# Schedule for forming the output-projection weight pieces in the attention phase

A Trainium2 kernel in raw Bass, reviewed for correctness before it was run.

## The reference

~~~python
import numpy as np
import jax
import jax.numpy as jnp
def _softmax(x, axis=-1):
    return jax.nn.softmax(x, axis=axis)
def _gelu(x):
    return jax.nn.gelu(x, approximate=True)
def _silu(x):
    return jax.nn.silu(x)
def _sigmoid(x):
    return jax.nn.sigmoid(x)
def _layernorm(x, axis=-1, eps=1e-05):
    m = jnp.mean(x, axis=axis, keepdims=True)
    v = jnp.var(x, axis=axis, keepdims=True)
    return (x - m) / jnp.sqrt(v + eps)
def _scatter_add(tgt, idx, src, axis=0):
    return tgt.at[idx].add(src)
def _segment_sum(src, seg, n):
    return jax.ops.segment_sum(src, seg, n)
kernel_name = 'mk_decoder_postln_d1_seqx_r4_2cb7d6'
def setup_inputs(seed: int=0):
    np.random.seed(seed)
    _w = jnp.asarray
    def _rec_inputs():
        import jax
        import jax.numpy as jnp
        _rk = jax.random.key(seed)
        x = -0.000125 + 0.9999 * jax.random.normal(jax.random.fold_in(_rk, 1), (2, 512, 512), jnp.float32)
        _lenS = 512 - jax.random.randint(jax.random.fold_in(_rk, 7), (2,), 0, max(1, 512 // 4) + 1, jnp.int32)
        _lenS2 = 1024 - jax.random.randint(jax.random.fold_in(_rk, 8), (2,), 0, max(1, 1024 // 4) + 1, jnp.int32)
        _ctx_2048P = jax.random.normal(jax.random.fold_in(_rk, 11), (2, 16, 512), jnp.float32)
        _ctx_2048c = jax.random.dirichlet(jax.random.fold_in(_rk, 511), 0.3 * jnp.ones((16,), jnp.float32), (2, 1024))
        _ctx_2048t = jnp.einsum('bsk,bkd->bsd', _ctx_2048c, _ctx_2048P)
        _ctx_2048t = _ctx_2048t * jax.lax.rsqrt(jnp.mean(jnp.square(_ctx_2048t)) + 1e-12) * 0.953939
        ctx_2048 = 0.00139358 + 0.999369 * (_ctx_2048t + 0.3 * jax.random.normal(jax.random.fold_in(_rk, 611), (2, 1024, 512), jnp.float32))
        return (x, ctx_2048)
    x, ctx_2048 = _rec_inputs()
    def _L0_attn_setup():
        import jax, jax.numpy as jnp
        import numpy as np
        BLOCK = 32
        NUM_HEADS = 16
        HEAD_DIM = 128
        FP4_GRID = jnp.array([0.0, 0.5, 1.0, 1.5, 2.0, 3.0, 4.0, 6.0], dtype=jnp.float32)
        def quantize_to_mxfp4(w, block_size=BLOCK):
            D, F = w.shape
            blocks = w.reshape(D // block_size, block_size, F)
            amax = jnp.max(jnp.abs(blocks), axis=1)
            e = jnp.floor(jnp.log2(jnp.maximum(amax, 1e-12) / 6.0))
            scale = jnp.exp2(e)
            v = blocks / scale[:, None, :]
            idx = jnp.argmin(jnp.abs(jnp.abs(v)[..., None] - FP4_GRID), axis=-1)
            codes = jnp.sign(v) * FP4_GRID[idx]
            return (codes.reshape(D, F).astype(jnp.float32), scale.astype(jnp.float32))
        def _mxfp4_matmul(x, codes, scales, block_size=BLOCK):
            w = codes * jnp.repeat(scales, block_size, axis=0)
            return x @ w
        key = jax.random.key(seed)
        ks = jax.random.split(key, 9)
        B, S, D = (2, 512, 512)
        feat = NUM_HEADS * HEAD_DIM
        x = jax.random.normal(ks[0], (B, S, D), dtype=jnp.float32)
        def make_w(k, din, dout):
            w = jax.random.normal(k, (din, dout), dtype=jnp.float32) * (1.0 / np.sqrt(din))
            return quantize_to_mxfp4(w, BLOCK)
        wq_codes, wq_scales = make_w(ks[1], D, feat)
        wk_codes, wk_scales = make_w(ks[2], D, feat)
        wv_codes, wv_scales = make_w(ks[3], D, feat)
        wo_codes, wo_scales = make_w(ks[4], feat, D)
        bq = jnp.zeros((feat,), jnp.float32)
        bk = jnp.zeros((feat,), jnp.float32)
        bv = jnp.zeros((feat,), jnp.float32)
        bo = jnp.zeros((D,), jnp.float32)
        return {'x': x, 'wq_codes': wq_codes, 'wq_scales': wq_scales, 'bq': bq, 'wk_codes': wk_codes, 'wk_scales': wk_scales, 'bk': bk, 'wv_codes': wv_codes, 'wv_scales': wv_scales, 'bv': bv, 'wo_codes': wo_codes, 'wo_scales': wo_scales, 'bo': bo}
    _L0_attn_all = _L0_attn_setup()
    _L0_attn_in = {k: v for k, v in _L0_attn_all.items() if k in ('wq_codes', 'wq_scales', 'bq', 'wk_codes', 'wk_scales', 'bk', 'wv_codes', 'wv_scales', 'bv', 'wo_codes', 'wo_scales', 'bo')}
    del _L0_attn_all
    def _L0_xattn_setup():
        import jax, jax.numpy as jnp
        import numpy as np
        key = jax.random.key(seed)
        k = jax.random.split(key, 6)
        B, S, D, NKV = (4, 1024, 512, 64)
        inv = D ** (-0.5)
        return {'x': jax.random.normal(k[0], (B, S, D), jnp.float32), 'W_qkv': jax.random.normal(k[1], (3 * D, D), jnp.float32) * inv, 'W_o': jax.random.normal(k[2], (D, D), jnp.float32) * inv, 'beta_q': jnp.array(1.0, jnp.float32), 'beta_k': jnp.array(1.0, jnp.float32), 'gate': jnp.array(0.0, jnp.float32), 'log_tau': jnp.array(0.0, jnp.float32), 'K_mem': jax.random.normal(k[3], (B, NKV, D), jnp.float32), 'V_mem': jax.random.normal(k[4], (B, NKV, D), jnp.float32), 'clip_k': 54}
    _L0_xattn_all = _L0_xattn_setup()
    _L0_xattn_in = {k: v for k, v in _L0_xattn_all.items() if k in ('W_qkv', 'W_o', 'beta_q', 'beta_k', 'gate', 'log_tau')}
    del _L0_xattn_all
    def _L0_ffn_setup():
        import jax, jax.numpy as jnp
        import numpy as np
        HIDDEN = 512
        INTER = 2048
        BATCH, LOCAL_SEQ = (2, 1024)
        key = jax.random.key(seed)
        k1, k2, k3 = jax.random.split(key, 3)
        h_shard = jax.random.normal(k1, (BATCH, LOCAL_SEQ, HIDDEN), dtype=jnp.float32)
        w_gate_up = jax.random.normal(k2, (2 * INTER, HIDDEN), dtype=jnp.float32) * 0.02
        w_down = jax.random.normal(k3, (HIDDEN, INTER), dtype=jnp.float32) * 0.02
        return {'h_shard': h_shard, 'w_gate_up': w_gate_up, 'w_down': w_down}
    _L0_ffn_all = _L0_ffn_setup()
    _L0_ffn_in = {k: v for k, v in _L0_ffn_all.items() if k in ('w_gate_up', 'w_down')}
    del _L0_ffn_all
    return {'x': x, 'ctx_2048': ctx_2048, 'L0_attn_wq_codes': _L0_attn_in['wq_codes'], 'L0_attn_wq_scales': _L0_attn_in['wq_scales'], 'L0_attn_bq': _L0_attn_in['bq'], 'L0_attn_wk_codes': _L0_attn_in['wk_codes'], 'L0_attn_wk_scales': _L0_attn_in['wk_scales'], 'L0_attn_bk': _L0_attn_in['bk'], 'L0_attn_wv_codes': _L0_attn_in['wv_codes'], 'L0_attn_wv_scales': _L0_attn_in['wv_scales'], 'L0_attn_bv': _L0_attn_in['bv'], 'L0_attn_wo_codes': _L0_attn_in['wo_codes'], 'L0_attn_wo_scales': _L0_attn_in['wo_scales'], 'L0_attn_bo': _L0_attn_in['bo'], 'L0_xattn_W_qkv': _L0_xattn_in['W_qkv'], 'L0_xattn_W_o': _L0_xattn_in['W_o'], 'L0_xattn_beta_q': _L0_xattn_in['beta_q'], 'L0_xattn_beta_k': _L0_xattn_in['beta_k'], 'L0_xattn_gate': _L0_xattn_in['gate'], 'L0_xattn_log_tau': _L0_xattn_in['log_tau'], 'L0_ffn_w_gate_up': _L0_ffn_in['w_gate_up'], 'L0_ffn_w_down': _L0_ffn_in['w_down']}
def reference(x, ctx_2048, L0_attn_wq_codes, L0_attn_wq_scales, L0_attn_bq, L0_attn_wk_codes, L0_attn_wk_scales, L0_attn_bk, L0_attn_wv_codes, L0_attn_wv_scales, L0_attn_bv, L0_attn_wo_codes, L0_attn_wo_scales, L0_attn_bo, L0_xattn_W_qkv, L0_xattn_W_o, L0_xattn_beta_q, L0_xattn_beta_k, L0_xattn_gate, L0_xattn_log_tau, L0_ffn_w_gate_up, L0_ffn_w_down):
    import jax
    import jax.numpy as jnp
    def _L0_attn_ref(x, wq_codes, wq_scales, bq, wk_codes, wk_scales, bk, wv_codes, wv_scales, bv, wo_codes, wo_scales, bo):
        import jax, jax.numpy as jnp
        import numpy as np
        BLOCK = 32
        NUM_HEADS = 16
        HEAD_DIM = 128
        FP4_GRID = jnp.array([0.0, 0.5, 1.0, 1.5, 2.0, 3.0, 4.0, 6.0], dtype=jnp.float32)
        def quantize_to_mxfp4(w, block_size=BLOCK):
            D, F = w.shape
            blocks = w.reshape(D // block_size, block_size, F)
            amax = jnp.max(jnp.abs(blocks), axis=1)
            e = jnp.floor(jnp.log2(jnp.maximum(amax, 1e-12) / 6.0))
            scale = jnp.exp2(e)
            v = blocks / scale[:, None, :]
            idx = jnp.argmin(jnp.abs(jnp.abs(v)[..., None] - FP4_GRID), axis=-1)
            codes = jnp.sign(v) * FP4_GRID[idx]
            return (codes.reshape(D, F).astype(jnp.float32), scale.astype(jnp.float32))
        def _mxfp4_matmul(x, codes, scales, block_size=BLOCK):
            w = codes * jnp.repeat(scales, block_size, axis=0)
            return x @ w
        B, S, D = x.shape
        q = _mxfp4_matmul(x, wq_codes, wq_scales) + bq
        k = _mxfp4_matmul(x, wk_codes, wk_scales) + bk
        v = _mxfp4_matmul(x, wv_codes, wv_scales) + bv
        q = q.reshape(B, S, NUM_HEADS, HEAD_DIM)
        k = k.reshape(B, S, NUM_HEADS, HEAD_DIM)
        v = v.reshape(B, S, NUM_HEADS, HEAD_DIM)
        scores = jnp.einsum('bqhd,bkhd->bhqk', q, k) / jnp.sqrt(jnp.float32(HEAD_DIM))
        attn = jax.nn.softmax(scores, axis=-1)
        out = jnp.einsum('bhqk,bkhd->bqhd', attn, v).reshape(B, S, NUM_HEADS * HEAD_DIM)
        return _mxfp4_matmul(out, wo_codes, wo_scales) + bo
    def _L0_xattn_ref(x, W_qkv, W_o, beta_q, beta_k, gate, log_tau, K_mem, V_mem, clip_k):
        import jax, jax.numpy as jnp
        import numpy as np
        D = x.shape[-1]
        scale = D ** (-0.5)
        qkv = x @ W_qkv.T
        Q = qkv[..., :D]
        alpha = jax.nn.sigmoid(gate)
        tau = jnp.exp(log_tau)
        coef = (alpha * beta_q + (1.0 - alpha) * beta_k) * scale * tau
        scores = coef * jnp.einsum('bsd,bnd->bsn', Q, K_mem)
        scores = scores - jnp.max(scores, axis=-1, keepdims=True)
        thr = jax.lax.top_k(scores, clip_k)[0][..., -1:]
        scores = jnp.where(scores < thr, -jnp.inf, scores)
        att = jax.nn.softmax(scores, axis=-1)
        out = jnp.einsum('bsn,bnd->bsd', att, V_mem)
        return out @ W_o.T
    def _L0_ffn_ref(h_shard, w_gate_up, w_down):
        import jax, jax.numpy as jnp
        import numpy as np
        HIDDEN = 512
        INTER = 2048
        BATCH, LOCAL_SEQ = (2, 1024)
        batch, local_seq, hidden = h_shard.shape
        gate_up = jnp.einsum('bsh,oh->bso', h_shard, w_gate_up)
        gate, up = jnp.split(gate_up, 2, axis=-1)
        h = jax.nn.silu(gate) * up
        out = jnp.einsum('bsi,hi->bsh', h, w_down)
        return out
    x = _layernorm(x + _L0_attn_ref(x, L0_attn_wq_codes, L0_attn_wq_scales, L0_attn_bq, L0_attn_wk_codes, L0_attn_wk_scales, L0_attn_bk, L0_attn_wv_codes, L0_attn_wv_scales, L0_attn_bv, L0_attn_wo_codes, L0_attn_wo_scales, L0_attn_bo), axis=-1)
    x = _layernorm(x + _L0_xattn_ref(x, L0_xattn_W_qkv, L0_xattn_W_o, L0_xattn_beta_q, L0_xattn_beta_k, L0_xattn_gate, L0_xattn_log_tau, ctx_2048, ctx_2048, 54), axis=-1)
    x = _layernorm(x + _L0_ffn_ref(x, L0_ffn_w_gate_up, L0_ffn_w_down), axis=-1)
    return x
_drawn_inputs = setup_inputs
def setup_inputs(seed=0):
    import zlib
    import numpy as np
    out = dict(_drawn_inputs(seed))
    spreads = {'L0_attn_bq': (0.0, 0.8),
     'L0_attn_bk': (0.0, 0.8),
     'L0_attn_bv': (0.0, 0.1),
     'L0_attn_bo': (0.0, 0.1)}
    factors = {'L0_attn_wq_scales': 2.869, 'L0_attn_wk_scales': 2.863}
    for name, (base, spread) in spreads.items():
        noise = np.random.default_rng([zlib.crc32(name.encode()), seed]).standard_normal(out[name].shape)
        drawn = base * np.exp(spread * noise) if base else spread * noise
        out[name] = jnp.asarray(drawn.astype(out[name].dtype))
    for name, factor in factors.items():
        out[name] = (out[name] * factor).astype(out[name].dtype)
    return out
~~~

## The kernel before

This version passed the check below.

Parts that the change does not touch are left out, as marked.

~~~python
from contextlib import ExitStack, nullcontext
import concourse.bass as bass
from concourse import mybir
F32 = mybir.dt.float32
F32R = mybir.dt.float32r
BF16 = mybir.dt.bfloat16
I32 = mybir.dt.int32
ALU = mybir.AluOpType
ACT = mybir.ActivationFunctionType
AX = mybir.AxisListType.X
ALLAXES = mybir.AxisListType.XYZWC
NB, S, D = 2, 512, 512
NH, HD = 16, 128
SC = float(HD) ** -0.5
NK = 1024
TOPK = 54
NM = 16
WARM = 18
EPS = 1e-5
NJ = 32
HB = [(2 * p + i, b) for p in range(6) for b in range(2) for i in range(2)]
HB += [(12 + i, b) for b in range(2) for i in range(4)]
WJ = []
for _j, (_h, _b) in enumerate(HB):
    WJ.append(WJ[_j - 2] if _j >= 2 and HB[_j - 2][0] == _h else _j)
AVEND = {(_h // 4, _b): _j for _j, (_h, _b) in enumerate(HB)}
class Sig:
    def __init__(self, sem, step=1):
        self.sem, self.step, self.n, self.value, self.known = sem, step, 0, {}, False
    def up(self, key=0):
        self.n += self.step
        self.value[key] = self.n
        return self.sem, self.step
    def at(self, key=0):
        return self.sem, self.value[key] if self.known else 0
    def settle(self):
        self.n, self.known = 0, True
class Chain:
    def __init__(self, sem, keys):
        self.sem, self.value = sem, {key: n + 1 for n, key in enumerate(keys)}
    def up(self, key):
        return self.sem, 1
    def at(self, key):
        return self.sem, self.value[key]
    def before(self, key):
        return self.sem, self.value[key] - 1
class Waits:
    def __init__(self, engine):
        self.engine, self.reached = engine, {}
    def wait_ge(self, sem, value):
        if self.reached.get(id(sem), 0) < value:
            self.reached[id(sem)] = value
            self.engine.wait_ge(sem, value)
class Count:
    def _one(self, *args, **kw):
        return self
    def If_ne(self, *args):
        return nullcontext()
    matmul = transpose = activation = tensor_tensor = tensor_scalar = scalar_tensor_tensor = _one
    tensor_reduce = tensor_copy = reciprocal = max = match_replace = bn_stats = bn_aggr = _one
    memset = affine_select = dma_start = load = then_inc = wait_ge = alloc_register = _one
class Search:
    def __init__(self):
        self.ready, self.done, self.live = set(), set(), {0: [0, 0], 1: [1, 0]}
        self.order = self._order()
    def _order(self):
        made = []
        while self.live:
            for z in sorted(self.live):
                n, s = self.live[z]
                if n not in self.ready:
                    continue
                made.append((n, s))
                self.live[z][1] += 1
                if s == 15:
                    self.done.add(n)
                    self.live[z] = [n + 2, 0]
                    if n + 2 > 7:
                        del self.live[z]
                    continue
                yield made
                made = []
        yield made
    def run(self, k):
        return [x for _ in range(k) for x in next(self.order, [])]
    def alone(self, n):
        z = n % 2
        if n in self.done:
            return []
        assert self.live[z][0] == n
        out = [(n, s) for s in range(self.live[z][1], 16)]
        self.done.add(n)
        self.live[z] = [n + 2, 0]
        if n + 2 > 7:
            del self.live[z]
        return out
    def until(self, n):
        out = []
        while n not in self.done:
            out += next(self.order, [])
        return out
def o_tile(i):
    j, qt = divmod(i, 4)
    return (j // 2 - 1, 2 * (j % 2) + qt - 2) if qt >= 2 and j >= 2 else None
def v_tile(i):
    j, qt = divmod(i, 4)
    u = j % 8
    if qt < 2:
        return None
    if u < 2 and j >= 8:
        return j // 8, 1, 2 * u + qt - 2
    if j < 2:
        return 0, 1, 2 * j + qt - 2
    if u >= 6 and j < 24:
        return j // 8 + 1, 0, 2 * (u - 6) + qt - 2
    return None
OPIECES = {0: 0, 3: 2, 8: 4, 11: 6, 16: 8, 19: 10, 24: 12, 26: 14}
def pieces_at(i):
    j, qt = divmod(i, 4)
    out = []
    if j % 8 in (4, 5) and qt < 2 and j < 24:
        out.append(("v", j // 8 + 1, 2 * (j % 8 - 4) + qt))
    if qt in (1, 2) and j + 3 < NJ and WJ[j + 3] == j + 3:
        out.append(("qk", j + 3, qt - 1))
    if qt >= 2 and j in OPIECES:
        out.append(("o", OPIECES[j] + qt - 2, 0))
    return out
LASTPIECE = [piece for i in range(4 * NJ) for piece in pieces_at(i)][-1]
def low_key(piece):
    return ("o", piece[1] // 2) if piece[0] == "o" else piece[:2]
def low_size(key):
    return 4 if key[0] == "v" else 2
def low_plan():
    queue = [(-1, ("v", 0, kt)) for kt in range(4)]
    looks, totals, col, seen, full = {}, {}, {}, {}, []
    for i in range(-1, 4 * NJ):
        if i >= 0:
            for item in list(full):
                if item[0] < i:
                    full.remove(item)
                    totals.setdefault(i, []).append(item[1])
        for _ in range(2):
            if queue and queue[0][0] < max(i, 0):
                piece = queue.pop(0)[1]
                key = low_key(piece)
                col.setdefault(key, len(col))
                looks.setdefault(i, []).append(piece)
                seen.setdefault(key, []).append(piece)
                if len(seen[key]) == low_size(key):
                    full.append((max(i, 0), key))
        if i >= 2:
            queue += [(i, piece) for piece in pieces_at(i - 2)]
    return looks, totals, col, seen
LOOKS, TOTALS, LOWCOL, LOWPIECES = low_plan()
KEYAT = {c: key for key, c in LOWCOL.items()}
def ring_plan():
    bank = {}
    def take(*key):
        bank[key] = 4 + (len(bank) + 1) % 4
    take("qk", 0, 0)
    take("qk", 0, 1)
    take("v", 0, 0, 3)
    for i in range(4 * NJ):
        j, qt = divmod(i, 4)
        if qt < 2 and j + 1 < NJ:
            take("qk", j + 1, qt)
        if qt == 0 and j > 0:
            take("av", j - 1)
        if o_tile(i):
            for h in range(2):
                take("o", *o_tile(i), h)
        if v_tile(i):
            take("v", *v_tile(i))
        if i == 4:
            take("factor")
        if i == 114:
            take("borow")
        if j == 30 and qt in (1, 2):
            take("x2t", 2 * qt - 2)
            take("x2t", 2 * qt - 1)
        if i in (123, 124):
            take("qx", 2 * (i - 123))
            take("qx", 2 * (i - 123) + 1)
        if i in (125, 126):
            take("xs", i - 125, 0)
            take("xs", i - 125, 1)
    take("av", NJ - 1)
    for tt in range(4):
        for h in range(2):
            take("o", NJ // 2 - 1, tt, h)
    return bank
BANK = ring_plan()
def row_writers(r):
    b, tt = divmod(r, 4)
    qs = [2 * p + b for p in range(6)]
    out = ["bo1"] + [(q, h) for q in qs for h in range(2)]
    if b == 0 and tt < 2:
        out += [(12, 0), (12, 1), (13, 0), (13, 1), "bo2"]
    elif b == 0:
        out += [(12, 0), (12, 1), "bo2", (13, 0), (13, 1)]
    else:
        out += ["bo2", (14, 0), (14, 1), (15, 0), (15, 1)]
    return out + ["ln1", "cross", "ln2", "ffn", "ln3"]
def scaled_by_act(q, tt, h):
    return h == 1 and (q < 15 or tt >= 2)
def decoder_layer(nc, xT, xn, wq, sq, wk, sk, wv, sv, wo, so, bqk, bv, bo,
                  xwq, xwo, ctxT, ctxn, scal, wg, wu, wd, rq, rk, out):
    with ExitStack() as top:
        P = [top.enter_context(nc.psum_tensor(f"p{i}", [128, 512], F32)) for i in range(8)]
        def sbt(ctx, name, shape, dt=F32):
            return ctx.enter_context(nc.sbuf_tensor(name, shape, dt))
        acc = sbt(top, "acc", [128, 8, 512])
        ident = sbt(top, "ident", [128, 128])
        bqk_t = sbt(top, "bqk_t", [128, 32])
        nms = sbt(top, "nms", [128, 4])
        rs = sbt(top, "rs", [128, 8])
        ri = sbt(top, "ri", [128, 16])
        dm = sbt(top, "dm", [128, 1])
        eps_t = sbt(top, "eps_t", [128, 1])
        sc_t = sbt(top, "sc_t", [128, 4])
        cf = sbt(top, "cf", [128, 8])
        st6 = sbt(top, "st6", [128, 8, 6])
        mv = sbt(top, "mv", [128, 8, 2])
        sd = sbt(top, "sd", [128, 8])
        rstd = sbt(top, "rstd", [128, 8])
        m8 = sbt(top, "m8", [128, 2, 8])
        nmx = sbt(top, "nmx", [128, 8])
        ones = sbt(top, "ones", [128, 1])
        mag = sbt(top, "mag", [128, 4, 4])
        flag = sbt(top, "flag", [1, 32])
        ssc = sbt(top, "ssc", [128, 2])
        JA = sbt(top, "JA", [128, 512], BF16)
        rsx = sbt(top, "rsx", [128, 8])
        rix = sbt(top, "rix", [128, 8])
        R1 = sbt(top, "R1", [128, 3 * 4096], F32R)
        WV = sbt(top, "WV", [128, 2, 4, 512], F32R)
        V = sbt(top, "V", [128, 2, 2, 4, 512], F32R)
        XT = R1[:, 0:8192].rearrange("p (b x k c) -> p b x k c", b=2, x=2, k=4)
        WQK = R1[:, 8192:12288].rearrange("p (s w x k c) -> p s w x k c", s=2, w=2, x=2, k=4)
        RAW = sbt(top, "RAW", [128, 4, 512])
        SCL = sbt(top, "SCL", [128, 4, 512])
        SX0 = sbt(top, "SX0", [128, 1024])
        ph1 = ExitStack()
        QK = sbt(ph1, "QK", [128, 2, 2, 2, 512], F32R)
        PT = sbt(ph1, "PT", [128, 2, 4, 512], F32R)
        OT = sbt(ph1, "OT", [128, 4, 2, 512], F32R)
        WO = sbt(ph1, "WO", [128, 2, 2, 2, 512], F32R)
        PR = sbt(ph1, "PR", [128, 2, 512])
        CB = sbt(ph1, "CB", [128, 512])
        BO = sbt(ph1, "BO", [128, 512])
        JK = sbt(ph1, "JK", [128, 512], BF16)
        ph1.close()
        ph2 = ExitStack()
        C1 = sbt(ph2, "C1", [128, 8192], F32R)
        SX = sbt(ph2, "SX", [128, 7, 1024])
        SG = sbt(ph2, "SG", [128, 2, 512])
        CN = sbt(ph2, "CN", [128, 2, 2, 512], F32R)
        ph2.close()
        XW = WV
        QX = V
        X2T = R1[:, 0:4096].rearrange("p (x k c) -> p x k c", x=2, k=4)
        OX = X2T
        CT0 = R1[:, 4096:12288].rearrange("p (k x c) -> p k x c", k=4, x=2)
        PX = R1[:, 4096:12288].rearrange("p (x k c) -> p x k c", x=2, k=8)
        CT1 = C1[:, :].rearrange("p (k x c) -> p k x c", k=4, x=2)
        CT = (CT0, CT1)
        WD = C1[:, 0:3072].rearrange("p (s x c) -> p s x c", s=3, x=2)
        HH = C1[:, 3072:5120].rearrange("p (s x c) -> p s x c", s=2, x=2)
        CN2 = C1[:, 5120:8192].rearrange("p (s x c) -> p s x c", s=3, x=2)
        WF = V[:, 0].rearrange("p x k c -> p (x k c)").rearrange("p (s x c) -> p s x c", s=4, x=2)
        X3 = (V[:, 1], R1[:, 4096:8192].rearrange("p (x k c) -> p x k c", x=2, k=4))
        HF = SX0[:, :].rearrange("p (s c) -> p s c", s=2)
        SCLW = SCL[:, :, :].rearrange("p (s a) c -> p s (a c)", s=2)
        WX = (SCLW[:, 0, :], SX[:, 0, :])
        OBUF = SX0[:, :].rearrange("p (s c) -> p s c", s=2)
        ONE = SX0[:, :].rearrange("p (s c) -> p s c", s=2)
        bv_f = mv[:, :, :].rearrange("p a b -> p (a b)")
        sr = SX0[:, 0:512].rearrange("p (w c) -> p w c", w=2)
        sx_ = SX0[:, 512:1024].rearrange("p (w c) -> p w c", w=2)
        tiny = st6[:, 0:3, :].rearrange("p a (b c) -> p (a b) c", c=2)
        tinyi = st6[:, 3:6, :].bitcast(I32).rearrange("p a (b c) -> p (a b) c", c=2)
        ref, dif, neq, cm, tmp, cc, rc = (tiny[:, i] for i in range(7))
        mski, k1 = tinyi[:, 0], tinyi[:, 1, 0:1]
        refi, cmi = ref.bitcast(I32), cm.bitcast(I32)
        def sx(n):
            return (SX0[:, :], SCLW[:, 1, :])[n] if n < 2 else SX[:, n - 1, :]
        def scaled_at(n):
            return OBUF[:, n % 2] if n < 58 else (CB, BO)[n % 2][:, :]
        def cn(n):
            s = n % 5
            return CN[:, s] if s < 2 else CN2[:, s - 2]
        def hh(n):
            return CN2[:, 0] if n == 2 * NM - 1 else HH[:, n % 2]
        def cols(t, width=128):
            return slice(t * width, (t + 1) * width)
        def quad(ap):
            return ap.rearrange("p (a c) -> p a c", a=4)
        def halves_of(piece):
            kind, n, a = piece
            if kind == "qk":
                return [WQK[:, n % 2, a, x].rearrange("p a c -> p (a c)") for x in range(2)]
            if kind == "v":
                return [WV[:, x, a] for x in range(2)]
            return [WO[:, (n // 2) % 2, n % 2, x] for x in range(2)]
        def blocks8(ss, h):
            return ss[:, h * 128:(h + 1) * 128].unsqueeze(1).to_broadcast((16, 8, 128))
        sigs = []
        def sig(name, step=1):
            sigs.append(Sig(top.enter_context(nc.semaphore("s_" + name)), step))
            return sigs[-1]
        raw_in = [sig(f"raw_in{k}", 16) for k in range(4)]
        scl_in = [sig(f"scl_in{k}", 16) for k in range(4)]
        one_in = [sig(f"one_in{k}", 16) for k in range(4)]
        x_in = [sig(f"x_in{k}", 16) for k in range(8)]
        acc_in = [sig(f"acc_in{b}", 16) for b in range(2)]
        masked_in = [sig(f"masked_in{w}", 16) for w in range(2)]
        bqk_in, sv0_in, small_in, scales_in, bo_in = (
# ... lines 318 to 330 left out
        rows = [Chain(top.enter_context(nc.semaphore(f"s_row{r}")), row_writers(r)) for r in range(8)]
# ... lines 332 to 1929 left out
def kernel(**inputs):
# ... lines 1931 to 1963 left out
    for name, v in arrays.items():
        v = np.ascontiguousarray(v)
        sent["in_" + name] = v
        args[name] = nc.dram_tensor("in_" + name, v.shape, mb.dt.from_np(v.dtype), kind="ExternalInput").ap()
    for name in ("rq", "rk"):
        args[name] = nc.dram_tensor(name, (16, 2048), mb.dt.float32, kind="Internal").ap()
    args["out"] = nc.dram_tensor("out_x", (8, 128, 512), mb.dt.float32, kind="ExternalOutput").ap()
# ... lines 1971 to 1974 left out
~~~

## The change

The attention phase forms the output-projection weights two heads at a time into a two-slot buffer `WO`, at trips chosen by the `OPIECES` table. The change moves the forming of the last head pair by one job, so the odd pairs follow the regular spacing 3, 11, 19, 27. This spreads weight preparation more evenly over the last block and keeps the pair slot free for longer. The low-half inspection plan, its flag columns and the semaphore values are all derived from the table and follow by themselves.

~~~diff
--- before.py
+++ after.py
@@ -113,9 +113,9 @@
         return 0, 1, 2 * j + qt - 2
     if u >= 6 and j < 24:
         return j // 8 + 1, 0, 2 * (u - 6) + qt - 2
     return None
-OPIECES = {0: 0, 3: 2, 8: 4, 11: 6, 16: 8, 19: 10, 24: 12, 26: 14}
+OPIECES = {0: 0, 3: 2, 8: 4, 11: 6, 16: 8, 19: 10, 24: 12, 27: 14}
 def pieces_at(i):
     j, qt = divmod(i, 4)
     out = []
     if j % 8 in (4, 5) and qt < 2 and j < 24:
~~~

## The check

The check is the build for the chip, then a run in the instruction-level simulator with its race detector on. The run must end, and the outputs must be finite and agree with the reference within bounds. The ways it can end:

A. it passes
B. a data race: two accesses to the same memory (SBUF, PSUM or DRAM) that nothing orders, a PSUM bank conflict among them
C. a semaphore race: a wait that different increments can meet, or an increment or clear that is not ordered with a wait and can change what the wait sees
D. deadlock or hang: instructions wait on each other for ever, whether the build finds the cycle, the simulator stops, or the run times out
E. NaN or inf turns up in an output or on the way
F. wrong values: finite, but they differ from the reference by more than the check allows
G. a read of memory that was never written or still holds another tile's data, or an access out of bounds
H. the build refuses the kernel: no space, an operand or instruction that the hardware rules do not allow, or a check of the builder such as low-precision accumulation
I. the chip stops the program with an error

## The review, before the run

The only edit is the entry for pieces 14 and 15, heads 14 and 15. It feeds `pieces_at`, `LASTPIECE` and `low_plan`. The engine programs are not shown, so their order inside a trip has to be inferred.

**Slot reuse in `WO`: safe.** Pieces 14 and 15 go to `WO[:, (n // 2) % 2, ...]`, slot 1, last held by pair 5. By `o_tile`, pair 5 is used by q = 10 and 11, which run in jobs 22 to 25 and end at trip 103. Forming moves from trips 106 and 107 to trips 110 and 111, further from that last read.

**Order of pieces: consistent.** The tail becomes qk29, qk30, o14, o15, qk31. `LASTPIECE` is still `("qk", 31, 1)`. Trip 110 now holds qk30's second half and o14. That is two pieces, as trip 106 held before.

**Flag columns: fit.** There are 4 v keys, 18 qk keys and 8 o keys, 30 in all, against `flag` of 32. The columns of `("o", 7)` and `("qk", 30)` swap. `KEYAT` and `Sig.value` are rebuilt from the same plan, so a wait keyed by name still names the right increment.

**First use of pair 7: the doubtful place.** The last four heads have another job order: `HB += [(12 + i, b) for b in range(2) for i in range(4)]`. Pair 7 therefore first serves q = 13, not q = 14. `o_tile` gives q = 13 at jobs 28 and 29, so the first use is trip 4·28+2 = 114. In the regular blocks, pair p is first needed at job 4p+2. That would be job 30 here, so the regular spacing does not carry over.

**Low-half plan, before the change.**
- o14 is made at 106, queued at 108 and looked at in 109.
- o15 is made at 107, queued at 109 and looked at in 110.
- The total is at 111 and the first use at 114, a margin of three trips.

**Low-half plan, after the change.**
- o14 is made at 110, queued at 112 and looked at in 113.
- o15 is made at 111, queued at 113 and looked at in 114.
- `full` receives `(114, ("o", 7))`, and `item[0] < i` puts the total at 115.
- The first use is still at 114, a margin of minus one.

The other planned keys keep a positive margin. Later v groups total at 32a+25 against use at 32a+26. qk keys total at 4j+6 against use at 4j+8.

**Consequence.** The tensor engine's o tile at trip 114 needs the `("o", 7)` flag to choose whether to run the low matmuls. `Sig.at` returns the settled value whatever the program order, so nothing shown rejects a wait on a later trip. The tensor engine would stop inside trip 114 until another engine reaches trip 115.

That engine must first finish its earlier work. This probably includes scaling the two heads of o(13, 0) or adding them to `acc`, or softmax work fed by scores issued later. Those need the matmuls that are waiting, which closes a cycle. The look at trip 114 is exposed in the same way if it follows the evacuation of that trip's o banks. The escape is that evacuation, adds and scores are skewed so that look and total come first; then this is only a stall.

**`borow` at trip 114.** It appears to need the bias contribution of all 16 pieces. Its last inputs now arrive at trip 111 or later, which adds pressure at the same place.

**Numerics and memory.** The wo scales are powers of two with no extra factor, so the wo low halves should be zero. A stale or skipped low term would hardly move the output. Shapes, banks (`ring_plan` does not read `OPIECES`) and the `row_writers` order are unchanged. Keyed waits make a race or an unwritten read unlikely.

The least trust belongs to the distance between the `("o", 7)` total at 115 and `o_tile(114)`.

Chances: A 0.22, B 0.04, C 0.01, D 0.62, E 0.01, F 0.04, G 0.03, H 0.02, I 0.01.

Forecast: D

## The result

The version deadlocked.

~~~text
DeadlockException: Deadlock detected!
simulate(): machine quiescent with 5 timeline(s) still parked — deadlock:
  core 0 I-10683: parked on SemWait { wait: SyncWait { sync_type: semaphore, id: 159, ant_name: Some("s_oproj"), wait_mode: sem_ge_imm, wait_value: Some(106), wait_reg: None }, receive_overhead_ns: 4 }
  core 0 I-12187: parked on SemWait { wait: SyncWait { sync_type: semaphore, id: 160, ant_name: Some("s_oscl"), wait_mode: sem_ge_imm, wait_value: Some(53), wait_reg: None }, receive_overhead_ns: 8 }
  core 0 I-308: parked on SemWait { wait: SyncWait { sync_type: semaphore, id: 138, ant_name: Some("s_w_lo_p"), wait_mode: sem_ge_imm, wait_value: Some(53), wait_reg: None }, receive_overhead_ns: 0 }
  core 0 I-4553: parked on SemWait { wait: SyncWait { sync_type: semaphore, id: 142, ant_name: Some("s_low_flag"), wait_mode: sem_ge_imm, wait_value: Some(29), wait_reg: None }, receive_overhead_ns: 12 }
  core 0 I-8577: parked on SemWait { wait: SyncWait { sync_type: semaphore, id: 159, ant_name: Some("s_oproj"), wait_mode: sem_ge_imm, wait_value: Some(105), wait_reg: None }, receive_overhead_ns: 11 }
  Core 0: ACT waits for PE, PE waits for PL, PL waits for ACT.
  The program has branches, so an instruction said to be still to come may never run.
  Core 0: ACT is stuck at I-10683 (EventSemaphore, just before kernel.py:902): s_oproj (Sem159) is 104 and must be >= 106. PE I-4561 (Matmult, kernel.py:612) would add 1, but comes 6 instructions after I-4553, where PE is stuck; 23 more instructions would add to it.
  Core 0: PE is stuck at I-4553 (TensorLoad, kernel.py:498): s_low_flag (Sem142) is 28 and must be >= 29. PL I-12196 (TensorReduce, kernel.py:1759) would add 1, but comes 6 instructions after I-12187, where PL is stuck; 1 more instruction would add to it.
  Core 0: PL is stuck at I-12187 (EventSemaphore, just before kernel.py:1772): s_oscl (Sem160) is 52 and must be >= 53. ACT I-10684 (Activation, kernel.py:902) would add 1, but comes 1 instruction after I-10683, where ACT is stuck; 9 more instructions would add to it.
  Core 0: SP is stuck at I-308 (DMACopy, kernel.py:369): s_w_lo_p (Sem138) is 52 and must be >= 53. PL I-12202 (TensorTensor, kernel.py:1755) would add 1, but comes 10 instructions after I-12187, where PL is stuck; 1 more instruction would add to it.
  Core 0: DVE is stuck at I-8577 (EventSemaphore, just before kernel.py:1336): s_oproj (Sem159) is 104 and must be >= 105. PE I-4561 (Matmult, kernel.py:612) would add 1, but comes 6 instructions after I-4553, where PE is stuck; 23 more instructions would add to it.
~~~

## The repair

A later version passed the same check. Against the failing version:

~~~diff
--- before.py
+++ after.py
@@ -108,28 +108,28 @@
     if qt < 2:
         return None
     if u < 2 and j >= 8:
         return j // 8, 1, 2 * u + qt - 2
     if j < 2:
         return 0, 1, 2 * j + qt - 2
     if u >= 6 and j < 24:
         return j // 8 + 1, 0, 2 * (u - 6) + qt - 2
     return None
-OPIECES = {0: 0, 3: 2, 8: 4, 11: 6, 16: 8, 19: 10, 24: 12, 27: 14}
+OPIECES = (2, 3, 14, 15, 34, 35, 46, 47, 66, 67, 78, 79, 98, 99, 104, 105)
 def pieces_at(i):
     j, qt = divmod(i, 4)
     out = []
     if j % 8 in (4, 5) and qt < 2 and j < 24:
         out.append(("v", j // 8 + 1, 2 * (j % 8 - 4) + qt))
     if qt in (1, 2) and j + 3 < NJ and WJ[j + 3] == j + 3:
         out.append(("qk", j + 3, qt - 1))
-    if qt >= 2 and j in OPIECES:
-        out.append(("o", OPIECES[j] + qt - 2, 0))
+    if i in OPIECES:
+        out.append(("o", OPIECES.index(i), 0))
     return out
 LASTPIECE = [piece for i in range(4 * NJ) for piece in pieces_at(i)][-1]
 def low_key(piece):
     return ("o", piece[1] // 2) if piece[0] == "o" else piece[:2]
 def low_size(key):
     return 4 if key[0] == "v" else 2
 def low_plan():
     queue = [(-1, ("v", 0, kt)) for kt in range(4)]
     looks, totals, col, seen, full = {}, {}, {}, {}, []
~~~

## Which parts matter

Each of these was run through the same check:

- only the part of the repair at lines 117 to 117 (from `OPIECES = {0: 0, 3: 2, 8: 4, 11: 6, 16: 8, 19: 10, 24: 12, 27: 14}`) of the failing version: was refused by the build ("IndexError: index 16 for dimension 0 is out of range [0, 16) for [16, 128, 512]. Note bass does not support negative indexing. /   line 1971, in kernel: decoder_layer(nc, **args) /   line 1911, in decoder_layer: program(count, Waits(count))")

## Why

**The cause.** The changed line `OPIECES = {0: 0, 3: 2, 8: 4, 11: 6, 16: 8, 19: 10, 24: 12, 27: 14}` forms pieces 14 and 15 at trips 110 and 111. `low_plan` queues a piece two trips later and looks at it at least one trip after that. Piece 14 is looked at in 113 and piece 15 in 114, so the total of `("o", 7)` falls in trip 115.

`o_tile` needs that pair earlier. Jobs 26 and 27 are heads 14 and 15 of batch 0, so q = 13 uses pair 7. Its first tile is at j = 28, qt = 2, which is trip 114. The flag is planned one trip after its first use.

**The tool's numbers fit that tile.**
- `s_oproj` is 104, which is 13 · 4 · 2, so q = 0 to 12 are done. The full count, 104 + 1 + 23, is 128 = 16 · 4 · 2. Values 105 and 106 are the two heads of tile (13, 0).
- `s_oscl` is 52 = 13 · 4. Its full count, 52 + 1 + 9 = 62, equals the true cases of `scaled_by_act`. Value 53 is tile (13, 0), h = 1.
- The plan totals 28 keys up to trip 114. The 29th is `("o", 7)`, and the 30th is `("qk", 31)`.

**Code order, then the cycle.**
- On PE, the flag load I-4553 precedes I-4561, which raises `s_oproj`.
- On ACT, the wait I-10683 precedes I-10684, which raises `s_oscl`.
- On PL, the wait I-12187 precedes the TensorReduce I-12196, which raises `s_low_flag`.

PE waits for flag 29 from PL. PL waits for `s_oscl` 53 from ACT. ACT waits for `s_oproj` 106 from PE. DVE (waiting for `s_oproj` 105) and SP (waiting for `s_w_lo_p` 53) are stuck behind this cycle and are not part of it.

Nothing printed refuses the plan: once settled, `Sig.at` returns `self.value[key]` wherever the increment stands.

**The repair.** The new table lists trips. Its first fourteen entries are the trips the failing dictionary already gave, so only `104, 105` change the schedule. Pieces 14 and 15 are now looked at in 107 and 108 and totalled in 109, five trips before use. Pair 5 last uses the same `WO` slot at trip 103, so trip 104 is still later.

This is a cure: the increment moves ahead of the wait that closed the cycle, and no check is relaxed.

The two changed lines in `pieces_at` are the lookup for the new form of the table. The `qt >= 2` test had to go because 104 and 105 have qt 0 and 1. The run of line 117 alone shows that the lines belong together: with the old lookup, j = 3 gives `OPIECES[3]` = 15, and qt = 3 makes it 16, the refused index. That run was refused in the build before any simulation, so it says nothing about the deadlock.

A smaller cure is `26: 14`, the value in the version before, which passed with the total at 111.

**Not settled.** The engine programs are left out, so the evidence does not show whether a total in trip 114 itself would do, nor what lies between I-12187 and I-12196.

## On a chip

It would very probably hang there too: the three engines wait on semaphores that only the others' later instructions raise, and the Trainium skill's page "Debugging Trainium Hangs" lists an unsatisfiable set of semaphore waits among the usual causes of a kernel hang. This rests on that page and on the cycle the simulator printed; no run on a chip is shown, and the tool notes that the program has branches.

## The review in hindsight

The review forecast D and had the cause. The deciding step was to set the planned trip against the first use: "`full` receives `(114, ("o", 7))`, and `item[0] < i` puts the total at 115", against `o_tile(114)`. Noticing that the last four heads have another job order, so that pair 7 first serves q = 13, is what made that comparison come out at minus one.

It also guessed the rest of the cycle from code it could not see: "This probably includes scaling the two heads of o(13, 0) or adding them to `acc`". The counts of 104 in `s_oproj` and 52 in `s_oscl` point to exactly that tile.

One side remark found no support. The `borow` item says that it "adds pressure at the same place", but the report does not name it, and the cycle closes without it. The warning that the look at trip 114 is exposed in the same way is neither confirmed nor refuted by the report.

## What to carry to other kernels

When a table that sets when something is made is edited, compute for each entry the trip of the final signal and the trip of the first wait on it, with every delay the planner adds. Do this at the end of the schedule especially, where the job order may differ and a regular spacing may not hold. Semaphore values derived by key keep the counts right but do not put an increment before its wait; if the signalling engine must first consume a result that the waiter makes after that wait, a signal planned one trip late is a deadlock and not a stall.
